# A change to a kernel

A Trainium2 kernel in raw Bass. Each change is traced through the code before it is run; then its result is given, and at the end why.

## The inputs

From the reference program:

~~~python
kernel_name = 'mk_prb_d2_jaxref_r8_8b8ce5'
~~~

The reference program's inputs, by name, type and shape:

~~~text
L0_attn_x: float32 [8, 512, 128]
L0_attn_w_qkv: float32 [384, 128]
L0_attn_b_qkv: float32 [384]
L0_attn_w_out: float32 [128, 128]
L0_attn_b_out: float32 [128]
L0_ffn_Ws1: float32 [128, 64]
L0_ffn_Ws2: float32 [64, 128]
L0_ffn_W1: float32 [8, 128, 64]
L0_ffn_W2: float32 [8, 64, 128]
L0_ffn_Wr: float32 [128, 8]
L1_attn_w_in: float32 [384, 128]
L1_attn_w_out: float32 [128, 128]
L1_attn_beta: float32 [16, 11]
L1_ffn_gamma_light: float32 [128]
L1_ffn_wq_light: float32 [128, 512]
L1_ffn_wkv_light: float32 [128, 1024]
L1_ffn_wo_light: float32 [512, 128]
L1_ffn_q_routing_token: float32 [128]
L1_ffn_kv_routing_token: float32 [128]
L1_ffn_gamma_heavy: float32 [128]
L1_ffn_wq_heavy: float32 [128, 512]
L1_ffn_wkv_heavy: float32 [1024, 128]
L1_ffn_wo_heavy: float32 [512, 128]
~~~

## The kernel

This version passes the check below. Parts that the changes do not touch are left out, as marked.

~~~python
import math
from contextlib import ExitStack
import concourse.bass as bass
from concourse import mybir
from concourse.alu_op_type import AluOpType as ALU
ACT = mybir.ActivationFunctionType
F32 = mybir.dt.float32
BF16 = mybir.dt.bfloat16
I32 = mybir.dt.int32
AX = mybir.AxisListType
P = 128
B, S, D = 8, 512, 128
T = S // P
H0, HD0 = 16, 8
NEG = -1e30
EPS = 1e-5
Q_PART = (0, 0, 1, 1, 0, 2)
K_PART = (0, 1, 0, 1, 2, 0)
ROW_POS = HD0 * len(Q_PART)
ROW_MAX = ROW_POS + 1
ROWS = ROW_MAX + 3
class Chain:
    def __init__(self, eng, sem, turn=0, per=0):
        self.eng, self.sem, self.base, self.per, self.n = eng, sem, turn * per, per, 0
    def __call__(self, ins, held=None):
        self.n += 1
        ins.then_inc(self.sem, 1)
        self.eng.wait_ge(self.sem, self.base + self.n)
        if held is not None:
            self.eng.sem_inc(held, 1)
    def close(self):
        assert self.per in (0, self.n), (self.per, self.n)
def inv_sqrt(dve, link, v, y, t, half):
    if half == 0:
        link(dve.tensor_scalar(y.bitcast(I32), v.bitcast(I32), 1, None, ALU.logical_shift_right))
        link(dve.tensor_scalar(y.bitcast(I32), y.bitcast(I32), -1.0, float(0x5F3759DF), ALU.mult, ALU.add))
    for _ in range(2):
        link(dve.tensor_tensor(t, y, y, ALU.mult))
        link(dve.scalar_tensor_tensor(t, t, -0.5, v, ALU.mult, ALU.mult))
        link(dve.scalar_tensor_tensor(y, t, 1.5, y, ALU.add, ALU.mult))
class Mem:
    def __init__(self, nc, ctx, phase=""):
        self.nc, self.ctx, self.phase, self.sems = nc, ctx, phase, []
    def sb(self, name, shape, dt=F32):
        return self.ctx.enter_context(self.nc.sbuf_tensor(self.phase + name, shape, dt))
    def sem(self, name):
        sem = self.ctx.enter_context(self.nc.semaphore(self.phase + name))
        self.sems.append(sem.num)
        return sem
LATE_LOADS = 11
BETA_FACTOR = (1.0, 1.0, 1.0, 4.0, 1.0, 4.0, 1.0, 4.0, 1.0, 8.0, 2.0)
ROOT2 = 2.0 ** 0.5
SQUARES = ((2, 1, ROOT2, 0.0), (4, 2, ROOT2, -ROOT2), (6, 3, 2.0 * ROOT2, 0.0), (8, 4, ROOT2, -ROOT2))
PRODUCTS = ((3, 2, -1.5, 1), (5, 2, -1.0, 3), (7, 4, -1.0, 3), (9, 6, -1.0, 3), (10, 4, -1.0, 6))
# ... lines 55 to 65 left out
        ps = g.ps
# ... lines 67 to 138 left out
        def _(pe):
            pe.wait_ge(ident_made, 1)
            pe.wait_ge(w_loaded, 80)
            for c in [*range(7), *range(8, 16)]:
                pe.transpose(ps[:, c // 4, (c % 4) * P:(c % 4 + 1) * P], nat[:, c, :], g.ident[:])
            pe.wait_ge(rep_made, 1)
            for r in range(4):
                ins = pe.transpose(ps[:, 4, r * P:(r + 1) * P], rep[:, r, :, :], g.ident[:])
            ins.then_inc(turned, 1)
# ... lines 148 to 172 left out
PRIME = 3
def upto(b, per, n):
    value = b * per + n + PRIME
    return max(value, 1) if isinstance(value, int) else value
def pipelined(eng, turn, plan):
    for i in range(-2, B):
        turn(i, plan(i >= 0, -1 <= i < B - 1, i < B - 2, i), i % 2)
MAX_UNITS = [(3, (h,)) for h in range(4)] + [(2, (h,)) for h in range(4)] + [(1, (0, 1)), (1, (2, 3)), (0, (0, 1, 2, 3))]
GROUPS = H0 // 4
N_MAX = GROUPS * len(MAX_UNITS)
EXP_UNITS = ([[(h, 0, 0)] for h in range(4)] + [[(h, 1, 0), (h, 3, 3 * P)] for h in range(4)]
             + [[(h, 2, 0), (h + 1, 2, 2 * P)] for h in (0, 2)])
N_GRP = len(EXP_UNITS)
N_EXP = GROUPS * N_GRP
SLOTS = 3
PT_SLOTS = 8
QUAD_ENDS = (3, 7, 9)
QUADS = len(QUAD_ENDS)
N_PV = GROUPS * QUADS
def quad_of(u):
    grp, u = divmod(u, N_GRP)
    return grp * QUADS + next(q for q, end in enumerate(QUAD_ENDS) if u <= end)
L0_AT = {"v": 1, "hidden": 3, "logits": 4.8, "max": (4, 47.5), "parts": 0.3, "minus_max": 2.92, "norm": (0.5, 2.5, 3.5, 4.6), "turn": 8.9,
         "lay_out": (26, 40.8), "project": (11.01, 18.9), "split": (1.54, 5), "weigh": 2.01, "scores": (-0.2, 40.5), "turn_out": 3.3,
         "out_turn": 46.1, "out_project": 48}
def l0_plan(p2, p1, front, i=None):
    at = {}
    def put(u, *step):
        at.setdefault(u, []).append(step)
    if p1:
        put(L0_AT["v"], "v"), put(L0_AT["hidden"], "hidden"), put(L0_AT["logits"], "logits")
        first, end = L0_AT["max"]
        step = (end - first) / N_MAX
        for k in range(N_MAX):
            put(first + k * step, "max", k)
        for grp in range(GROUPS):
            last = first + ((grp + 1) * len(MAX_UNITS) - 1) * step
            put(last + L0_AT["parts"], "parts", grp)
            put(last + L0_AT["minus_max"], "minus_max", grp)
    if front:
        [put(u, "norm", n) for n, u in enumerate(L0_AT["norm"])]
        put(L0_AT["turn"], "turn")
        [put(u, "lay_out", n) for n, u in enumerate(L0_AT["lay_out"])]
        for n, u in enumerate(L0_AT["project"]):
            put(u, "project", n)
            for x, d in enumerate(L0_AT["split"]):
                put(u + d, "split", n, x)
    if p2:
        first, end = L0_AT["scores"]
        step = (end - first) / N_EXP
        for u in range(N_EXP):
            put(first + u * step, "scores", u)
            if u % N_GRP in QUAD_ENDS:
                put(first + (u + L0_AT["weigh"]) * step, "weigh", quad_of(u))
        for grp in range(GROUPS):
            put(first + (N_GRP * (grp + 1) + L0_AT["turn_out"]) * step, "turn_out", grp)
        put(L0_AT["out_turn"], "out_turn"), put(L0_AT["out_project"], "out_project")
    return [step for u in sorted(at) for step in at[u]]
def layer0(nc, g, w):
    with ExitStack() as ctx:
        m = Mem(nc, ctx, "l0_")
        ps = g.ps
# ... lines 235 to 242 left out
        qS, kS = g.qS, g.kS
# ... lines 244 to 253 left out
        mT = m.sb("mT", [12, S], BF16)
        PT = m.sb("PT", [P, PT_SLOTS, S])
        OT = m.sb("OT", [P, S])
# ... lines 257 to 259 left out
        (xn_made, turned, xnT_made, qk_proj, full_made, rest_made, second_made, split, stored, laid, laid_late,
         v_proj, v_made, h_proj, relu, squared, l_proj, l_made, scored, maxed, m_made, m_turned, mT_made, mlaid,
         st_made, exped, pv_done, OT_made, OT_turned, o_made, o_turned, oT_made, acc_made, x_made, x_bias, xnT_kept) = loop_sems = tuple(
            m.sem(n) for n in (
                "xn_made turned xnT_made qk_proj full_made rest_made second_made split stored laid laid_late "
                "v_proj v_made h_proj relu squared l_proj l_made scored maxed m_made m_turned mT_made mlaid "
                "st_made exped pv_done OT_made OT_turned o_made o_turned oT_made acc_made x_made x_bias xnT_kept").split())
        rows_set, rows_laid, v_set, m_clear, bq_made, dch_pre, dch_post, held = (
            m.sem(n) for n in "rows_set rows_laid v_set m_clear bq_made dch_pre dch_post held".split())
        BANK_M, BANK_S, BANK_O = 7, 2, 5
        BANKS_MAX = (0, 1, 6)
        by_feature = nc.dram_tensor("by_feature", [2, 3, P, S], BF16).ap()
        LOADS = 2 * len(Q_PART) + 1
        EMPTIED = {"v": (v_made, 1), "hidden": (relu, 1), "logits": (l_made, 1), "minus_max": (mT_made, GROUPS),
                   "turn": (xnT_made, 1), "project": (full_made, 2), "turn_out": (o_made, GROUPS),
                   "out_turn": (oT_made, 1), "out_project": (x_made, 1)}
        AHEAD = {"v": 1, "hidden": 1, "logits": 1, "max": 1, "parts": 1, "minus_max": 1, "norm": 2, "turn": 2, "project": 2, "split": 2, "lay_out": 2,
                 "scores": 0, "weigh": 0, "turn_out": 0, "out_turn": 0, "out_project": 0}
        g.spent_sems = range(g.spent_sems.start, max(m.sems) + 1)
        block = ctx.enter_context(nc.Block())
        @block.sync
        def _(sp):
            for sem in loop_sems:
                sp.sem_inc(sem, PRIME)
            sp.wait_ge(rows_set, 4)
            for a in range(2):
                for rows, r, kind in [(kS[a], ROW_POS, 0), (qS[a], ROW_POS, 1)] + [(kS[a], ROW_MAX + c, 2) for c in range(3)]:
                    sp.dma_start(rows[r:r + 1, :, :], fixed[:, kind:kind + 1, :].to_broadcast([1, H0, S])).then_inc(rows_laid, 16)
            def turn(i, plan, a):
                for name, *idx in plan:
                    b = i + AHEAD[name]
                    n = idx[0] if idx else 0
                    if name == "minus_max":
                        sp.wait_ge(mT_made, upto(b, GROUPS, n + 1))
                        sp.dma_start(qS[1 - a][ROW_MAX:ROW_MAX + 3, 4 * n:4 * n + 4, :], mT[:]).then_inc(mlaid, 16)
                    elif name == "split" and idx[1] == 1:
                        sp.wait_ge(split, upto(b, 2, n + 1))
                        sp.wait_ge(laid, upto(b, 16 * LOADS, 0))
                        sp.wait_ge(laid_late, upto(b, 16 * LOADS, 0))
                        sp.dma_start(by_feature[n].rearrange("c p s -> p c s"), part[:, n, :, :]).then_inc(stored, 16)
                    elif name == "lay_out":
                        sp.wait_ge(stored, upto(b, 32, 32))
                        sp.sem_inc(held, 1)
                        sp.wait_ge(st_made, upto(b - 2, N_EXP, N_EXP // 2 * (n + 1)) if b >= 2 else 1)
                        half, landed = slice(n * H0 // 2, (n + 1) * H0 // 2), laid_late if n else laid
                        sp.dma_start(qS[a][ROW_MAX:ROW_MAX + 3, half, :], none[:].to_broadcast([3, H0 // 2, S])).then_inc(landed, 16)
                        for rows, side, parts in ((qS[a], 0, Q_PART), (kS[a], 1, K_PART)):
                            for r, c in enumerate(parts):
                                sp.dma_start(rows[HD0 * r:HD0 * r + HD0, half, :],
                                             by_feature[side, c].rearrange("(h d) s -> d h s", d=HD0)[:, half, :]).then_inc(landed, 16)
            pipelined(sp, turn, l0_plan)
            sp.wait_ge(mlaid, upto(B, 16 * GROUPS, 0))
        @block.gpsimd
        def _(pool):
# ... lines 314 to 318 left out
            pool.memset(mpart_full[:].bitcast(F32), 0.0).then_inc(m_clear, 1)
            pool.wait_ge(m_clear, 1)
            for a in range(2):
                pool.memset(va[a][:, :, :, HD0:32], 0.0).then_inc(v_set, 1)
            pool.wait_ge(v_set, 2)
            for a in range(2):
                pool.memset(va[a][:, :, :, HD0:HD0 + 1], 1.0).then_inc(v_set, 1)
            def turn(i, plan, a):
                for name, *idx in plan:
                    b = i + AHEAD[name]
                    n = idx[0] if idx else 0
                    if name == "hidden":
                        pool.wait_ge(relu, upto(b, 1, 1))
                        pool.wait_ge(acc_made, upto(b - 1, 1, 0))
                        pool.tensor_tensor(h2[1 - a][:], hr[:], hr[:], ALU.mult).then_inc(squared, 1)
                    elif name == "norm" and n == 3:
                        pool.wait_ge(xn_made, upto(b, 1, 1))
                        x_b = g.xs[:, bass.ds(b * T, T), :]
                        pool.tensor_tensor(x_b, x_b, g.bo[:].rearrange("p (a d) -> p a d", a=1).to_broadcast([P, T, P]),
                                           ALU.add).then_inc(x_bias, 1)
                    elif name == "turn":
                        pool.wait_ge(xnT_made, upto(b, 1, 1))
                        pool.sem_inc(held, 1)
                        pool.tensor_copy(g.xnT_all[:, bass.ds(b * S, S)], xnT[:]).then_inc(xnT_kept, 1)
            pipelined(pool, turn, l0_plan)
        @block.tensor
        def _(pe):
            pe.wait_ge(v_set, 4)
            def turn(i, plan, a):
                before = []
                for parts in {-2: (), -1: ((False, False, True),), B - 1: ((True, True, False),)}.get(
                        i, ((False, True, True), (True, True, True))):
                    name, *idx = [step for step in l0_plan(*parts) if step[0] in EMPTIED][-1]
                    before.append((name, i - 1 + AHEAD[name], idx[0] if idx else 0))
                for name, *idx in plan:
                    b = i + AHEAD[name]
                    n = idx[0] if idx else 0
                    if name in EMPTIED:
                        for last, of, k in before:
                            sem, per = EMPTIED[last]
                            pe.wait_ge(sem, upto(of, per, k + 1))
                        before = [(name, b, n)]
                    if name == "turn":
                        pe.wait_ge(xn_made, upto(b, 1, 1))
                        for t in range(T):
                            ins = pe.transpose(ps[:, BANK_M, t * P:(t + 1) * P], xn[:, t, :], g.ident[:])
                        ins.then_inc(turned, 1)
                    elif name == "project":
                        pe.wait_ge(xnT_made, upto(b, 1, 1))
                        pe.matmul(ps[:, BANK_M, :], lhsT=g.wt[:, n, :], rhs=xnT[:], start=True, stop=True).then_inc(qk_proj, 1)
# ... lines 369 to 380 left out
                    elif name == "max":
                        grp, u = divmod(n, len(MAX_UNITS))
                        qt, heads = MAX_UNITS[u]
                        N = (qt + 1) * P
                        if n == 0:
                            pe.wait_ge(rows_laid, 16 * 10)
                            pe.wait_ge(laid, upto(b, 16 * LOADS, 16 * LOADS))
                        if n == N_MAX // 2:
                            pe.wait_ge(laid_late, upto(b, 16 * LOADS, 16 * LOADS))
                        pe.wait_ge(maxed, upto(b, N_MAX, n - 2))
                        bank = BANKS_MAX[(b * N_MAX + n) % 3]
                        q, k = qS[1 - a], kS[1 - a]
                        for x, hh in enumerate(heads):
                            h = 4 * grp + hh
                            pe.matmul(ps[:, bank, x * N:(x + 1) * N], lhsT=q[:, h, qt * P:(qt + 1) * P],
                                      rhs=k[:, h, 0:N], start=x == 0, stop=False)
                        X = len(heads)
                        diagonals = ps[:, bank, 0:X * N].rearrange("p (x k) -> p x k", x=X)[:, :, N - P:N]
                        pe.matmul(diagonals, lhsT=g.identb[:], rhs=g.maskb[:, 0:1, :].to_broadcast([P, X, P]),
                                  start=False, stop=True).then_inc(scored, 1)
                    elif name == "minus_max":
                        pe.wait_ge(m_made, upto(b, GROUPS, n + 1))
                        for t in range(T):
                            ins = pe.transpose(ps[:, BANK_M, :].bitcast(BF16)[:, t * P:(t + 1) * P], mpart_full[:, t, :],
                                               g.identb[:])
                        ins.then_inc(m_turned, 1)
                    elif name == "scores":
                        grp, u = divmod(n, N_GRP)
                        if u == 0:
                            pe.wait_ge(mlaid, upto(b, 16 * GROUPS, 16 * (grp + 1)))
                        pe.wait_ge(exped, upto(b, N_EXP, n - SLOTS + 1))
                        for hh, kt, c in EXP_UNITS[u]:
# ... lines 413 to 417 left out
                        pe.matmul(diagonals, lhsT=g.identb[:], rhs=g.maskb[:, 1:2, :].to_broadcast([P, len(blocks), P]),
                                  start=False, stop=True).then_inc(st_made, 1)
                    elif name == "weigh":
                        grp, quad = divmod(n, QUADS)
                        end = grp * N_GRP + QUAD_ENDS[quad]
                        pe.wait_ge(exped, upto(b, N_EXP, end + 1))
                        if n == 0:
                            pe.wait_ge(v_made, upto(b, 1, 1))
                        if quad == 0:
                            pe.wait_ge(OT_made, upto(b, GROUPS, grp))
                        first = grp * N_GRP + (QUAD_ENDS[quad - 1] + 1 if quad else 0)
                        parts = [(kt, hh, u, c) for u in range(first, end + 1) for hh, kt, c in EXP_UNITS[u % N_GRP]]
# ... lines 430 to 433 left out
                    elif name == "turn_out":
                        pe.wait_ge(OT_made, upto(b, GROUPS, n + 1))
                        for t in range(T):
                            ins = pe.transpose(ps[:, BANK_M, t * P:(t + 1) * P], OT[:, t * P:(t + 1) * P], g.ident[:])
                        ins.then_inc(OT_turned, 1)
                    elif name == "out_turn":
                        pe.wait_ge(o_made, upto(b, GROUPS, GROUPS))
                        for t in range(T):
                            ins = pe.transpose(ps[:, BANK_M, t * P:(t + 1) * P], o[:, t, :], g.ident[:])
                        ins.then_inc(o_turned, 1)
                    elif name == "out_project":
                        pe.wait_ge(oT_made, upto(b, 1, 1))
                        pe.wait_ge(squared, upto(b, 1, 1))
                        for t in range(T):
                            out = ps[:, BANK_M, t * P:(t + 1) * P]
                            pe.matmul(out, lhsT=oT[:, t * P:(t + 1) * P], rhs=g.wt[:, 3, :], start=True, stop=False)
                            ins = pe.matmul(out, lhsT=h2[a][:, t * P:(t + 1) * P], rhs=g.ws2[:], start=False, stop=True)
                        ins.then_inc(acc_made, 1)
            pipelined(pe, turn, l0_plan)
        @block.scalar
        def _(act):
            act.mul(bq[:], g.bqkv[:, 0:1], HD0 ** -0.5).then_inc(bq_made, 1)
            act.wait_ge(bq_made, 1)
            def turn(i, plan, a):
                for name, *idx in plan:
                    b = i + AHEAD[name]
                    n = idx[0] if idx else 0
                    if name == "turn":
                        act.wait_ge(turned, upto(b, 1, 1))
                        act.wait_ge(l_proj, upto(b, 1, 0))
                        act.wait_ge(xnT_kept, upto(b, 1, 0))
                        act.copy(xnT[:], ps[:, BANK_M, :]).then_inc(xnT_made, 1)
                    elif name == "project":
                        act.wait_ge(qk_proj, upto(b, 2, n + 1))
                        act.wait_ge(rest_made, upto(b, 2, n))
                        act.wait_ge(stored, upto(b, 32, 16 * n - 16))
                        bias, scale = (bq[:], HD0 ** -0.5) if n == 0 else (g.bqkv[:, 1:2], 1.0)
                        act.activation(full[:], ps[:, BANK_M, :], ACT.Identity, bias=bias, scale=scale)
                        act.activation(part[:, n, 0, :], ps[:, BANK_M, :], ACT.Identity, bias=bias, scale=scale).then_inc(full_made, 1)
                    elif name == "split" and idx[1] == 0:
                        act.wait_ge(rest_made, upto(b, 2, n + 1))
                        act.copy(part[:, n, 1, :], rest[:]).then_inc(second_made, 1)
                    elif name == "hidden":
                        act.wait_ge(h_proj, upto(b, 1, 1))
                        act.wait_ge(squared, upto(b, 1, 0))
                        act.activation(hr[:], ps[:, BANK_M, :], ACT.Relu).then_inc(relu, 1)
                    elif name == "minus_max":
                        act.wait_ge(m_turned, upto(b, GROUPS, n + 1))
                        act.wait_ge(mlaid, upto(b, 16 * GROUPS, 16 * n))
                        act.copy(mT[:], ps[:, BANK_M, :].bitcast(BF16)[0:12, 0:S]).then_inc(mT_made, 1)
                    elif name == "scores":
                        act.wait_ge(st_made, upto(b, N_EXP, n + 1))
                        act.wait_ge(pv_done, upto(b, N_PV, quad_of(n - PT_SLOTS) + 1))
                        act.activation(PT[:, n % PT_SLOTS, :], ps[:, BANK_S + n % SLOTS, :], ACT.Exp).then_inc(exped, 1)
                    elif name == "weigh" and n % QUADS == QUADS - 1:
                        grp = n // QUADS
                        act.wait_ge(pv_done, upto(b, N_PV, n + 1))
                        act.wait_ge(OT_turned, upto(b, GROUPS, grp))
                        act.copy(OT[:], ps[:, BANK_O, :]).then_inc(OT_made, 1)
                    elif name == "out_turn":
                        act.wait_ge(o_turned, upto(b, 1, 1))
                        act.wait_ge(acc_made, upto(b, 1, 0))
                        act.copy(oT[:], ps[:, BANK_M, :]).then_inc(oT_made, 1)
            pipelined(act, turn, l0_plan)
        @block.vector
        def _(dve):
            chains = {}
            def turn(i, plan, a):
                link = chains.setdefault(i < 0, Chain(dve, dch_pre if i < 0 else dch_post))
                for name, *idx in plan:
                    b = i + AHEAD[name]
                    n = idx[0] if idx else 0
                    if name == "norm" and n == 0:
                        if b == 2:
                            dve.wait_ge(g.x_loaded, 16)
                        for t in range(T):
                            ins = dve.bn_stats(st[:, t, :], g.xs[:, bass.ds(b * T + t, 1), :])
                        link(ins, held)
                        for t in range(T):
                            ins = dve.bn_aggr(mv[:, t, :], st[:, t, :])
                        link(ins)
                        link(dve.tensor_scalar(rstd[:, 0, :], mv[:, :, 1], EPS, None, ALU.add))
                    elif name == "norm" and n < 3:
                        inv_sqrt(dve, link, rstd[:, 0, :], rstd[:, 1, :], rstd[:, 2, :], n - 1)
                    elif name == "norm":
                        dve.wait_ge(turned, upto(b, 1, 0))
                        for t in range(T):
# ... lines 521 to 523 left out
                    elif name == "split" and idx[1] == 0:
                        dve.wait_ge(full_made, upto(b, 2, n + 1))
                        dve.wait_ge(split, upto(b, 2, n))
                        dve.tensor_tensor(rest[:], full[:], part[:, n, 0, :], ALU.subtract).then_inc(rest_made, 1)
                    elif name == "split":
                        dve.wait_ge(second_made, upto(b, 2, n + 1))
                        dve.tensor_tensor(part[:, n, 2, :], rest[:], part[:, n, 1, :], ALU.subtract).then_inc(split, 1)
                    elif name == "v":
                        dve.wait_ge(v_set, 4)
# ... lines 533 to 543 left out
                    elif name == "max":
                        grp, u = divmod(n, len(MAX_UNITS))
                        qt, heads = MAX_UNITS[u]
                        if u == 0:
                            dve.wait_ge(m_made, upto(b, GROUPS, grp - 1))
                        dve.wait_ge(scored, upto(b, N_MAX, n + 1))
                        dve.tensor_reduce(mx[:, grp % 2, qt, heads[0]:heads[-1] + 1],
                                          ps[:, BANKS_MAX[(b * N_MAX + n) % 3], 0:len(heads) * (qt + 1) * P].rearrange("p (h k) -> p h k", h=len(heads)),
                                          AX.X, ALU.max).then_inc(maxed, 1)
                    elif name == "parts":
                        dve.wait_ge(maxed, upto(b, N_MAX, (n + 1) * len(MAX_UNITS)))
                        dve.wait_ge(m_turned, upto(b, GROUPS, n))
                        link(dve.tensor_copy(mpart[:, :, 0, :], mx[:, n % 2]))
                        link(dve.tensor_tensor(mrest[:], mx[:, n % 2], mpart[:, :, 0, :], ALU.subtract))
                        link(dve.tensor_copy(mpart[:, :, 1, :], mrest[:]))
                        dve.tensor_tensor(mpart[:, :, 2, :], mrest[:], mpart[:, :, 1, :], ALU.subtract).then_inc(m_made, 1)
                    elif name == "turn_out":
                        dve.wait_ge(OT_turned, upto(b, GROUPS, n + 1))
                        dve.wait_ge(o_turned, upto(b, 1, 0))
                        O = ps[:, BANK_M, :].rearrange("p (t h d) -> p t h d", t=T, h=4)
# ... lines 564 to 577 left out
def gates(nc, g):
    N = B * T
# ... lines 580 to 605 left out
        def _(act):
            act.wait_ge(topped, 1)
            act.activation(d[:, 1, :], d[:, 0, :], ACT.Exp).then_inc(exped, 1)
        @block.sync
        def _(sp):
            sp.wait_ge(g.late_loaded, 16 * LATE_LOADS)
        @block.gpsimd
        def _(pool):
            pool.sem_clear(g.spent_sems)
        @block.tensor
        def _(pe):
            pe.wait_ge(counted, 1)
            pe.matmul(g.ps[:, 0, 0:1], lhsT=g.ones[:], rhs=total[:], start=True, stop=True).then_inc(summed, 1)
# ... lines 619 to 621 left out
        ps = g.ps
# ... lines 623 to 632 left out
        def _(sp):
            for turns in (added, g_turned, gated, squared, y_made):
                sp.sem_inc(turns, 1)
        @block.gpsimd
        def _(pool):
            with pool.If(pool.value_load(g.any_gate[0:1, 0:1]) > 0):
                pool.memset(esel[:], 1.0).then_inc(e_set, 1)
                pool.wait_ge(e_set, 1)
                pool.affine_select(out=esel[:], in_=esel[:], compare_op=ALU.is_equal, fill=0.0, base=0,
                                   pattern=[[-2, 4], [-1, 2], [0, 64]], channel_multiplier=1).then_inc(e_set, 1)
# ... lines 643 to 667 left out
        def _(act):
            with act.If(act.value_load(g.any_gate[0:1, 0:1]) > 0):
                with act.Fori(0, B) as i:
                    act.wait_ge(g_turned, i + 2)
                    act.copy(gT[:], ps[0:8, 0, :]).then_inc(gT_made, 1)
                    for c in range(4):
                        act.wait_ge(h_made, i * 4 + c + 1)
                        act.wait_ge(gated, i * 4 + 1)
                        act.activation(r[:, c, :], ps[:, 1 + c % 2, :], ACT.Relu).then_inc(relu_made, 1)
# ... lines 677 to 693 left out
KEEP = (256, 128)
FETCH = tuple(min(k * 9.0 / 8.0, S) for k in KEEP)
N_ITERS = 50
INNER = 7
OUTER = (N_ITERS - 1) // INNER
CAP = 80.0
ROUTES = 2 * B
PICKS = KEEP[0] // 8
FILL_SLOTS = 5
TURN_SLOTS = 13
PICKED = {B - 4: 9, B - 3: 9, B - 2: 10, B - 1: PICKS - 28}
CUT_TURNS = B - 4
def routing_slots(i):
# ... lines 707 to 717 left out
        first = sum(count for turn, count in PICKED.items() if turn < i)
# ... lines 719 to 721 left out
    return [[(name, int(n)) for name, n in (step.split() for step in slot)] for slot in slots]
def over(steps, slots, end):
    spread, each = [], len(slots) / end
    for k, step in enumerate(steps):
        for slot in slots[int(k * each):int((k + 1) * each)] if k < end else ():
            spread.extend(slot)
        spread.append(step)
    return spread if end < len(steps) else spread + [step for slot in slots[int(end * each):] for step in slot]
FRONT = ([("turn_xn", 0), ("turn_xr", 0), ("cheb_k", 0), ("cheb_q", 0), ("cheb_v", 0)]
# ... lines 731 to 733 left out
COST = {"sum_keys": 0.75, "cheb_project": 0.5, "kv": 0}
GAPS = {"scores": 4, "turned_scores": 3, "weigh": 2, "turn_out": 2, "project_out": 0.4}
BESIDE = {(0, "turned_scores"): [("keys", 0)], (0, "weigh"): [("keys", 1)], (0, "turn_out"): [("keys", 2), ("queries", 0)],
          (1, "scores"): [("keys", 3), ("queries", 1)], (1, "turned_scores"): [("keys", 4), ("queries", 2)],
          (1, "weigh"): [("queries", 3)], (1, "turn_out"): [("queries", 4)],
          (3, "scores"): [("norm", 0)], (3, "turn_out"): [("norm", 1)]}
def l1_plan(windows, front, norm, i):
    if i == B - 1:
        return last_l1_plan()
    return l1_turn_plan(windows, front, norm, i)
def l1_turn_plan(windows, front, norm, i):
    pieces = list(FRONT) if front else []
    each = sum(COST.get(name, 1) for name, _ in FRONT) / (T * sum(GAPS.values()))
# ... lines 747 to 764 left out
def last_l1_plan():
    order = ["scores 0", "scores 1", "pick", "turned_scores 0", "weigh 0", "turned_scores 1", "scores 2", "turn_out 0", "project_out 0",
             "pick", "weigh 1", "turned_scores 2", "scores 3", "turn_out 1", "project_out 1", "pick", "pick", "place 0", "weigh 2",
             "turned_scores 3", "turn_out 2", "project_out 2", "place 1", "weigh 3", "turn_out 3", "project_out 3"]
    picks = iter(range(PICKS - PICKED[B - 1], PICKS))
    steps = [step.split() if step != "pick" else ("pick", next(picks)) for step in order]
    assert next(picks, None) is None
    return [(name, int(n)) for name, n in steps]
def layer1(nc, g):
    HL, HDL = 8, 64
    with ExitStack() as ctx:
        m = Mem(nc, ctx, "l1_")
        ps = g.ps
# ... lines 778 to 798 left out
        PT = m.sb("PT", [P, 2, S])
# ... lines 800 to 803 left out
        E = m.sb("E", [P, 64])
# ... lines 805 to 812 left out
        var, rstd, norm, fine, tmp = (ob[:, 2, k * B * T:(k + 1) * B * T] for k in range(5))
# ... lines 814 to 838 left out
        Y_COLS = slice(384, 512)
        PER = {"sum_keys": T, "cheb_out": 3, "cheb_project": 4, "local_q": 4, "local_k": 4, "local_v": 4}
        DONE = {"turn_xn": xn_turned, "turn_xr": xr_turned, "cheb_k": k_proj, "cheb_q": q_proj, "cheb_v": v_proj,
                "local_q": lq_proj, "local_k": lk_proj, "local_v": lv_proj, "sum_keys": kv_prod, "cheb_out": c_out,
                "cheb_project": c_proj}
        EMPTIED = {"turn_xn": (xnT_made, 1), "turn_xr": (xlT_made, 1), "cheb_k": (raw_made, 2), "cheb_q": (raw_made, 2),
# ... lines 845 to 859 left out
        def batch_of(i, name):
            return i + (2 if name == "norm" else 1 if name in DONE or name in ("keys", "queries", "kv") else 0)
        def score_banks(i, n):
            return 4 if i == B - 1 and n % 2 else 0
        def turn_bank(i):
            return 6 if i == B - 1 else 0
        def key_tile(order):
            return tk[:, order, :, :].rearrange("p t d -> p (t d)")
        def query_tile(order):
            return tq[:, order, :]
# ... lines 870 to 876 left out
            def turn(i, plan, a):
                for name, n in plan:
                    if name == "fetch":
                        sp.wait_ge(s_stored, 16 * B)
                        sp.dma_start(s[:], g.s_dram.rearrange("r b (e n) -> (r b e) n", e=8)).then_inc(s_loaded, 16)
                    elif name == "score":
                        sp.wait_ge(score_made, 1)
                        sp.dma_start(g.sc_dram.rearrange("r (e n) -> (r e) n", e=8), E[:]).then_inc(score_out, 16)
                        sp.wait_ge(score_out, 16)
                        sp.dma_start(sc[:], g.sc_dram).then_inc(score_in, 16)
            pipelined(sp, turn, l1_plan)
        @block.gpsimd
        def _(pool):
            pool.memset(tk[:, 0, :, :], 1.0).then_inc(ones_set, 1)
            pool.memset(tq[:, 0, :], 1.0).then_inc(ones_set, 1)
            for a in range(2):
                pool.memset(lv[a][:], 1.0).then_inc(ones_set, 1)
            pool.memset(minus[:], -ROOT2).then_inc(ones_set, 1)
# ... lines 895 to 1055 left out
        def _(act):
            def square(t, n, squared):
                order, of, scale, bias = SQUARES[n]
                act.activation(t(order), t(of), ACT.Square, bias=minus[:] if bias else 0.0, scale=scale).then_inc(squared, 1)
# ... lines 1060 to 1067 left out
            def turn(i, plan, a):
                nxt = 1 - a
                for name, n in plan:
                    b = batch_of(i, name)
                    if name in DONE:
                        full = ps[:, bank_of[name, n], :]
                        if name not in ("sum_keys", "cheb_out", "cheb_project", "local_v"):
                            act.wait_ge(DONE[name], upto(b, PER.get(name, 1), n + 1))
                    if name == "turn_xn":
                        act.wait_ge(q_proj, upto(b, 1, 0))
# ... lines 1078 to 1138 left out
        def _(dve):
# ... lines 1140 to 1167 left out
            def turn(i, plan, a):
                nxt = 1 - a
                link = chains.setdefault(i < 0, Chain(dve, dch_pre if i < 0 else dch_post))
                for name, n in plan:
# ... lines 1172 to 1187 left out
                    elif name == "cheb_k":
                        dve.wait_ge(raw_made, upto(b, 2, 1))
                        dve.wait_ge(kv_prod, upto(b, T, 0))
                        dve.tensor_scalar(tk[:, 1, :, :].rearrange("p t d -> p (t d)"), raw[:, 1, :], 1.0, -1.0,
                                          ALU.min, ALU.max).then_inc(tk1, 1)
                    elif name == "cheb_q":
                        dve.wait_ge(raw_made, upto(b, 2, 2))
                        dve.wait_ge(c_out, upto(b, 3, 0))
                        dve.tensor_scalar(tq[:, 1, :], raw[:, 0, :], 1.0, -1.0, ALU.min, ALU.max).then_inc(tq1, 1)
                    elif name == "keys" and n > 0:
                        for x in ((0,), (1,), (2,), (3, 4))[n - 1]:
# ... lines 1199 to 1216 left out
                        def k(order):
                            return kvT[:, order, :]
                        def shared(order, times):
                            return kvT[:, order:order + 1, :].to_broadcast([P, times, 32])
# ... lines 1221 to 1260 left out
                    elif name == "weigh":
                        dve.wait_ge(pv_done, upto(b, T, n + 1))
                        dve.wait_ge(o_turned, upto(b, T, n))
                        O = ps[:, 2:4, 0:4 * (HDL + 1)].rearrange("p b (c d) -> p b c d", c=4)
# ... lines 1265 to 1280 left out
                    elif name == "spread" and n == 0:
                        dve.wait_ge(s_loaded, 16)
                        dve.tensor_reduce(col[:, MX:MX + 1], s[:], AX.X, ALU.max).then_inc(rmax_made, 1)
                    elif name == "spread":
                        dve.wait_ge(max_turned, 1)
# ... lines 1286 to 1338 left out
FILLS = [("gather", 0), ("turn_pick", 0), ("turn_xg", 0), ("kept_q", 0), ("kept_k", 0), ("kept_k", 1), ("kept_v", 0), ("kept_v", 1),
         ("scatter", 0)]
def heavy_plan(attend, front, pick, i):
    order = ["scores 0", "scores 1", "gather 0", "turn_pick 0", "turn_xg 0", "turned_scores 0", "turned_scores 1",
             "pick 0", "kept_q 0", "weigh 0", "weigh 1", "kept_k 0", "kept_k 1", "turn_out 0", "kept_v 0",
             "project_out 0", "kept_v 1", "scatter 0"]
    mine = {"gather": front, "turn_xg": front, "turn_pick": front, "kept_q": front, "kept_k": front, "kept_v": front, "pick": pick}
    steps = [(name, int(n)) for name, n in (step.split() for step in order)]
    return [(name, n) for name, n in steps if mine.get(name, attend)]
def heavy(nc, g, out):
    HL, HDL = 8, 64
    NK, NQ = KEEP
    KT = NK // P
    with ExitStack() as ctx:
        m = Mem(nc, ctx, "hv_")
        ps = g.ps
# ... lines 1355 to 1364 left out
        PT = m.sb("PT", [P, 2, KT, S])
# ... lines 1366 to 1375 left out
        dch_pre, dch_post, held, ones_set, stored = (m.sem(n) for n in "dch_pre dch_post held ones_set stored".split())
        Y_COLS = slice(384, 512)
        BANK = {fill: 6 + k % 2 for k, fill in enumerate(FILLS)}
        DONE = {"gather": (gathered, xg_made, 1), "turn_xg": (xg_turned, xgT_made, 1), "turn_pick": (pick_turned, pickT_made, 1),
# ... lines 1380 to 1382 left out
        def batch_of(i, name):
            return i + (2 if name == "pick" else 1 if name != "scatter" and name in DONE else 0)
        @block.sync
        def _(sp):
            for sem in loop_sems:
                sp.sem_inc(sem, PRIME)
            def turn(i, plan, a):
                for name, n in plan:
                    b = batch_of(i, name)
                    if name == "scatter":
                        sp.wait_ge(x_made, upto(b, 1, 1))
                        sp.dma_start(out[bass.ds(b, 1)].rearrange("b (t p) d -> p (b t) d", p=P),
                                     g.xs[:, bass.ds(b * T, T), :]).then_inc(stored, 16)
            pipelined(sp, turn, heavy_plan)
            sp.wait_ge(stored, 16 * B)
        @block.gpsimd
        def _(pool):
            for a in range(2):
                pool.memset(v[a][:], 1.0).then_inc(ones_set, 1)
# ... lines 1402 to 1490 left out
            def turn(i, plan, a):
                nxt = 1 - a
                for name, n in plan:
                    b = batch_of(i, name)
                    if name in ("gather", "turn_xg", "kept_q", "kept_k"):
                        done, _, per = DONE[name]
                        act.wait_ge(done, upto(b, per, n + 1))
                        full = ps[:, BANK[name, n], :]
                    if name == "gather":
                        act.wait_ge(xg_turned, upto(b, 1, 0))
                        act.wait_ge(v_made, upto(b, 2, 0))
                        kept = full[:, 0:(KT + 1) * (D + 1)].rearrange("p (c d) -> p c d", d=D + 1)
                        act.copy(wk[:], kept[:, 0:KT, D])
                        act.copy(xg[:].rearrange("p (c d) -> p c d", d=D), kept[:, :, 0:D]).then_inc(xg_made, 1)
                    elif name == "turn_xg":
                        act.wait_ge(v_proj, upto(b, 2, 0))
                        act.activation(xgT[:], full[:, 0:NK + NQ], ACT.Identity, bias=0.0, scale=g.gh[:]).then_inc(xgT_made, 1)
                    elif name == "kept_q":
                        act.wait_ge(scored, upto(b - 1, 2, 0))
                        act.mul(q[nxt][:], full.rearrange("p (c n) -> p c n", c=4), HDL ** -0.5).then_inc(q_made, 1)
                    elif name == "kept_k":
                        act.copy(k[nxt][:, 2 * n:2 * n + 2, :], full.rearrange("p (c n) -> p c n", c=2)).then_inc(k_made, 1)
                    elif name == "turned_scores":
                        act.wait_ge(st_made, upto(b, 2, n + 1))
                        act.wait_ge(pv_done, upto(b - 1, 2, n + 1))
                        act.activation(PT[:, n], ps[:, 2 * n:2 * n + 2, :], ACT.Exp).then_inc(exped, 1)
                    elif name == "turn_out":
                        act.wait_ge(o_turned, upto(b, 1, 1))
                        act.wait_ge(y_done, upto(b, 1, 0))
                        act.copy(oT[:], ps[:, 0, :]).then_inc(oT_made, 1)
                    elif name == "project_out":
                        act.wait_ge(y_done, upto(b, 1, 1))
                        act.wait_ge(scattered, upto(b, 1, 0))
                        act.copy(y[:], ps[:, 5, Y_COLS]).then_inc(y_made, 1)
            pipelined(act, turn, heavy_plan)
        @block.vector
        def _(dve):
            dve.wait_ge(ones_set, 2)
            chains = {}
            def turn(i, plan, a):
                nxt = 1 - a
                link = chains.setdefault(i < 0, Chain(dve, dch_pre if i < 0 else dch_post))
                for name, n in plan:
                    b = batch_of(i, name)
                    if name == "pick":
                        dve.wait_ge(pick_turned, upto(b, 1, 0))
                        for t in range(T):
                            dve.tensor_scalar(pick[:, t, 0:NK], g.iota[:], g.place[:, t, bass.ds(b, 1)], None, ALU.is_equal)
                            ins = dve.tensor_scalar(pick[:, t, NK:NK + NQ], g.iota[:, 0:NQ], g.place[:, t, bass.ds(b + B, 1)],
                                                    None, ALU.is_equal)
                        ins.then_inc(picked, 1)
                    elif name == "turn_pick":
                        dve.wait_ge(pick_turned, upto(b, 1, 1))
                        dve.wait_ge(scattered, upto(b - 1, 1, 0))
                        dve.tensor_copy(pickT[nxt][:], ps[:, BANK[name, n], :]).then_inc(pickT_made, 1)
                    elif name == "kept_v":
                        dve.wait_ge(v_proj, upto(b, 2, n + 1))
                        dve.wait_ge(xg_made, upto(b, 1, 1))
                        dve.wait_ge(pv_done, upto(b - 1, 2, 0))
                        dve.tensor_scalar(v[nxt][:, n, :, 0:HDL], ps[:, BANK[name, n], :].rearrange("p (h d) -> p h d", h=HL),
                                          wk[:, n:n + 1], None, ALU.mult).then_inc(v_made, 1)
                    elif name == "scores":
                        dve.wait_ge(scored, upto(b, 2, n + 1))
                        dve.wait_ge(below_made, upto(b - 1, 2, n + 1))
                        scores = ps[:, 2 * n:2 * n + 2, :].rearrange("p b (c k) -> p (b c) k", c=2)
                        mine = mx[:, 4 * n:4 * n + 4]
                        link(dve.tensor_reduce(mine, scores, AX.X, ALU.max))
                        dve.wait_ge(st_made, upto(b - 1, 2, n + 1))
                        dve.tensor_tensor(below[:, n], scores, mine.rearrange("p (h a) -> p h a", a=1).to_broadcast([P, 4, NK]),
                                          ALU.subtract).then_inc(below_made, 1)
                    elif name == "weigh":
                        dve.wait_ge(pv_done, upto(b, 2, n + 1))
                        if n == 0:
                            dve.wait_ge(o_turned, upto(b, 1, 0))
                        O = ps[:, 4 + n, 0:4 * (HDL + 1)].rearrange("p (c d) -> p c d", c=4)
                        link(dve.reciprocal(rsum[:, n, :], O[:, :, HDL]))
                        dve.tensor_tensor(o[:, :, n, :], O[:, :, 0:HDL],
                                          rsum[:, n, :].rearrange("p (c a) -> p c a", a=1).to_broadcast([P, 4, HDL]),
                                          ALU.mult).then_inc(o_made, 1)
                    elif name == "scatter":
                        dve.wait_ge(scattered, upto(b, 1, 1))
                        for t in range(T):
                            x_t = g.xs[:, bass.ds(b * T + t, 1), :]
                            ins = dve.scalar_tensor_tensor(
                                x_t, ps[:, BANK[name, n], t * P:(t + 1) * P].rearrange("p (a d) -> p a d", a=1),
                                g.weight[:, t, bass.ds(b + B, 1)], x_t, ALU.mult, ALU.add)
                        ins.then_inc(x_made, 1)
            pipelined(dve, turn, heavy_plan)
            dve.wait_ge(x_made, upto(B, 1, 0))
class Shared:
    def __init__(self, nc, ctx):
        m = Mem(nc, ctx)
        self.ps = ctx.enter_context(nc.psum_tensor("ps", [P, 8, 512], F32))
# ... lines 1584 to 1600 left out
        self.logits = m.sb("logits", [P, B * T, 8])
# ... lines 1602 to 1609 left out
        self.s_dram = nc.dram_tensor("s_dram", [2, B, S], F32).ap()
        self.sc_dram = nc.dram_tensor("sc_dram", [2 * B, S], F32).ap()
# ... lines 1612 to 1624 left out
_INS = ['L0_attn_x', 'L0_attn_w_qkv', 'L0_attn_b_qkv', 'L0_attn_w_out', 'L0_attn_b_out', 'L0_ffn_Ws1', 'L0_ffn_Ws2',
# ... lines 1626 to 1628 left out
def kernel(**inputs):
# ... lines 1630 to 1634 left out
    for name in _INS:
        a = _np.ascontiguousarray(inputs[name])
        arrays[f"in_{name}_dram"] = a
        args[name] = nc.dram_tensor(f"in_{name}_dram", a.shape, mybir.dt.from_np(a.dtype), kind="ExternalInput").ap()
    out = nc.dram_tensor("out_0_dram", (B, S, D), F32, kind="ExternalOutput").ap()
# ... lines 1640 to 1643 left out
~~~

## The check

Each version is built for the chip and then run in the instruction-level simulator with its race detector on. The run must end, and the outputs must be finite and agree with the reference within bounds. A version can fail by a data race, a semaphore race, a deadlock, NaN or inf, wrong values, a read of memory that it has not written, or a refusal by the build. The simulator fills memory that was never written with NaN and refuses most reads of bytes that still belong to an earlier tile. The race detector takes semaphore waits and drains, with what follows from them, as order. Queue order serves between TensorE's matmuls and transposes, except in the row-tile case below; on another engine it does not order a compute instruction's write after an earlier compute instruction's read, whatever the distance. It also counts as data races, when nothing orders them, two engines on one PSUM bank and 32-partition quadrant, reads included; two matmuls from different row tiles of one tiling mode into one bank and quadrant; and two Pool instructions in which different Q7 cores both read or both write the same 16 partitions, the cores being counted from each operand's start partition. A wait on an engine's compute instruction covers its earlier compute instructions. Most reads of SBUF or PSUM bytes last written under another tensor's name are refused, padding included.

## Change 1, to the kernel above

~~~diff
--- before.py
+++ after.py
@@ -192,23 +192,32 @@
 def quad_of(u):
     grp, u = divmod(u, N_GRP)
     return grp * QUADS + next(q for q, end in enumerate(QUAD_ENDS) if u <= end)
-L0_AT = {"v": 1, "hidden": 3, "logits": 4.8, "max": (4, 47.5), "parts": 0.3, "minus_max": 2.92, "norm": (0.5, 2.5, 3.5, 4.6), "turn": 8.9,
+L0_AT = {"v": 1, "hidden": 3, "logits": 4.8, "max": (2.5, 46), "parts": 0.3, "minus_max": 2.92, "norm": (0.5, 2.5, 3.5, 4.6), "turn": 8.9,
          "lay_out": (26, 40.8), "project": (11.01, 18.9), "split": (1.54, 5), "weigh": 2.01, "scores": (-0.2, 40.5), "turn_out": 3.3,
          "out_turn": 46.1, "out_project": 48}
+AHEAD = {"v": 1, "hidden": 1, "logits": 1, "norm": 2, "turn": 2, "project": 2, "split": 2, "lay_out": 2,
+         "scores": 0, "weigh": 0, "turn_out": 0, "out_turn": 0, "out_project": 0}
+def ahead(name, idx):
+    if name == "max":
+        return 1 if idx[0] < N_MAX // 2 else 0
+    if name in ("parts", "minus_max"):
+        return 1 if idx[0] < GROUPS // 2 else 0
+    return AHEAD[name]
 def l0_plan(p2, p1, front, i=None):
     at = {}
     def put(u, *step):
         at.setdefault(u, []).append(step)
     if p1:
         put(L0_AT["v"], "v"), put(L0_AT["hidden"], "hidden"), put(L0_AT["logits"], "logits")
-        first, end = L0_AT["max"]
-        step = (end - first) / N_MAX
-        for k in range(N_MAX):
-            put(first + k * step, "max", k)
-        for grp in range(GROUPS):
-            last = first + ((grp + 1) * len(MAX_UNITS) - 1) * step
-            put(last + L0_AT["parts"], "parts", grp)
-            put(last + L0_AT["minus_max"], "minus_max", grp)
+    first, end = L0_AT["max"]
+    step = (end - first) / N_MAX
+    for half, wanted in ((1, p2), (0, p1)):
+        for k in range(N_MAX // 2) if wanted else ():
+            put(first + (k + (1 - half) * N_MAX // 2) * step, "max", half * N_MAX // 2 + k)
+        for j in range(GROUPS // 2) if wanted else ():
+            last = first + ((j + 1 + (1 - half) * GROUPS // 2) * len(MAX_UNITS) - 1) * step
+            put(last + L0_AT["parts"], "parts", half * GROUPS // 2 + j)
+            put(last + L0_AT["minus_max"], "minus_max", half * GROUPS // 2 + j)
     if front:
         [put(u, "norm", n) for n, u in enumerate(L0_AT["norm"])]
         put(L0_AT["turn"], "turn")
@@ -273,8 +282,6 @@
         EMPTIED = {"v": (v_made, 1), "hidden": (relu, 1), "logits": (l_made, 1), "minus_max": (mT_made, GROUPS),
                    "turn": (xnT_made, 1), "project": (full_made, 2), "turn_out": (o_made, GROUPS),
                    "out_turn": (oT_made, 1), "out_project": (x_made, 1)}
-        AHEAD = {"v": 1, "hidden": 1, "logits": 1, "max": 1, "parts": 1, "minus_max": 1, "norm": 2, "turn": 2, "project": 2, "split": 2, "lay_out": 2,
-                 "scores": 0, "weigh": 0, "turn_out": 0, "out_turn": 0, "out_project": 0}
         g.spent_sems = range(g.spent_sems.start, max(m.sems) + 1)
         block = ctx.enter_context(nc.Block())
         @block.sync
@@ -287,11 +294,11 @@
                     sp.dma_start(rows[r:r + 1, :, :], fixed[:, kind:kind + 1, :].to_broadcast([1, H0, S])).then_inc(rows_laid, 16)
             def turn(i, plan, a):
                 for name, *idx in plan:
-                    b = i + AHEAD[name]
+                    b = i + ahead(name, idx)
                     n = idx[0] if idx else 0
                     if name == "minus_max":
                         sp.wait_ge(mT_made, upto(b, GROUPS, n + 1))
-                        sp.dma_start(qS[1 - a][ROW_MAX:ROW_MAX + 3, 4 * n:4 * n + 4, :], mT[:]).then_inc(mlaid, 16)
+                        sp.dma_start(qS[b % 2][ROW_MAX:ROW_MAX + 3, 4 * n:4 * n + 4, :], mT[:]).then_inc(mlaid, 16)
                     elif name == "split" and idx[1] == 1:
                         sp.wait_ge(split, upto(b, 2, n + 1))
                         sp.wait_ge(laid, upto(b, 16 * LOADS, 0))
@@ -325,7 +332,7 @@
                 pool.memset(va[a][:, :, :, HD0:HD0 + 1], 1.0).then_inc(v_set, 1)
             def turn(i, plan, a):
                 for name, *idx in plan:
-                    b = i + AHEAD[name]
+                    b = i + ahead(name, idx)
                     n = idx[0] if idx else 0
                     if name == "hidden":
                         pool.wait_ge(relu, upto(b, 1, 1))
@@ -346,12 +353,11 @@
             pe.wait_ge(v_set, 4)
             def turn(i, plan, a):
                 before = []
-                for parts in {-2: (), -1: ((False, False, True),), B - 1: ((True, True, False),)}.get(
-                        i, ((False, True, True), (True, True, True))):
-                    name, *idx = [step for step in l0_plan(*parts) if step[0] in EMPTIED][-1]
-                    before.append((name, i - 1 + AHEAD[name], idx[0] if idx else 0))
+                if i > -2:
+                    name, *idx = [step for step in l0_plan(i > 0, i <= B - 1, i < B - 1) if step[0] in EMPTIED][-1]
+                    before.append((name, i - 1 + ahead(name, idx), idx[0] if idx else 0))
                 for name, *idx in plan:
-                    b = i + AHEAD[name]
+                    b = i + ahead(name, idx)
                     n = idx[0] if idx else 0
                     if name in EMPTIED:
                         for last, of, k in before:
@@ -389,7 +395,7 @@
                             pe.wait_ge(laid_late, upto(b, 16 * LOADS, 16 * LOADS))
                         pe.wait_ge(maxed, upto(b, N_MAX, n - 2))
                         bank = BANKS_MAX[(b * N_MAX + n) % 3]
-                        q, k = qS[1 - a], kS[1 - a]
+                        q, k = qS[b % 2], kS[b % 2]
                         for x, hh in enumerate(heads):
                             h = 4 * grp + hh
                             pe.matmul(ps[:, bank, x * N:(x + 1) * N], lhsT=q[:, h, qt * P:(qt + 1) * P],
@@ -456,7 +462,7 @@
             act.wait_ge(bq_made, 1)
             def turn(i, plan, a):
                 for name, *idx in plan:
-                    b = i + AHEAD[name]
+                    b = i + ahead(name, idx)
                     n = idx[0] if idx else 0
                     if name == "turn":
                         act.wait_ge(turned, upto(b, 1, 1))
@@ -501,7 +507,7 @@
             def turn(i, plan, a):
                 link = chains.setdefault(i < 0, Chain(dve, dch_pre if i < 0 else dch_post))
                 for name, *idx in plan:
-                    b = i + AHEAD[name]
+                    b = i + ahead(name, idx)
                     n = idx[0] if idx else 0
                     if name == "norm" and n == 0:
                         if b == 2:
~~~

### Trace

1. Hunks in order.
 - `L0_AT["max"]` goes from (4, 47.5) to (2.5, 46). `AHEAD` moves to module level without max, parts and minus_max. `ahead(name, idx)` is new. `l0_plan` places max 22..43 and parts/minus_max 2, 3 under `p2` (batch i), and max 0..21 and parts/minus_max 0, 1 under `p1` (batch i+1).
 - The `AHEAD` inside `layer0` is removed.
 - SP: `ahead`, and `qS[b % 2]` in the minus_max DMA.
 - Pool: `ahead`.
 - PE: `ahead`; `before` is rebuilt from one `l0_plan(i > 0, i <= B - 1, i < B - 1)`. This feeds the waits that protect PSUM bank 7.
 - PE max: `qS[b % 2], kS[b % 2]`.
 - ACT and DVE: `ahead`.

2. Does each batch get all 44 max units, once and in order? Turn -2 has neither p1 nor p2. Turn -1 has p1: batch 0, n 0..21. Turn 0 has p2: batch 0, n 22..43 from position 2.5, then batch 1, n 0..21 from 2.5 + 22*0.98864 = 24.25. Turn 7 has p2 only: batch 7, n 22..43. The running number b*44+n therefore rises by one, so `BANKS_MAX[(b * N_MAX + n) % 3]` and `pe.wait_ge(maxed, upto(b, N_MAX, n - 2))` keep their meaning: three units back has been reduced before the bank is rewritten.

3. Are the buffers right? For n < 22, b = i+1 and b % 2 = 1 - a as before. For n >= 22, b = i and b % 2 = a. Python gives -1 % 2 = 1, but max in turn -1 has b = 0, so index 0, which is 1 - a with a = 1. Turn -2's layout wrote `qS[a]` with a = 0 for batch 0. The indices agree.

4. Does a layout overwrite heads that are still to be maximised? In turn i, lay_out 0 sits at 26 and writes heads 0..7 of buffer a for batch i+2. Batch i's max on those heads ran in turn i-1. SP waits for `st_made` at 20 of batch i, and PE issued those maxima before those scores; matmuls complete in program order. lay_out 1 at 40.8 writes heads 8..15 after `st_made` 40, while the last max of batch i is at 2.5 + 21*0.98864 = 23.26. That is closed by the `st_made` wait.

5. Do the maxima arrive before the scores that use them? The score step is 40.7/40 = 1.0175. Group 2 starts at 20.15 and group 3 at 30.3. The minus_max positions are 12.39 + 2.92 = 15.3 and 23.26 + 2.92 = 26.18. Groups 0 and 1 of the next batch get theirs at 37.06 and 47.93 of the preceding turn. SP issues minus_max 3 after lay_out 0 (26), which needs scores 19, at 19.13 on PE; scores 30 comes later still. No cycle appears here. `pe.wait_ge(mlaid, upto(b, 16 * GROUPS, 16 * (grp + 1)))` still guards the read, and ACT's `mlaid` wait before rewriting mT keeps one DMA in flight.

6. Is mx kept until it is split? Group 0 of batch b waits `m_made` at 4b-1 (plus PRIME), which is group 2 of batch b-1, the last user of mx[:, 0]. parts 2 in turn i is at 12.69 and waits for `m_turned` of group 1, whose transpose is at 47.93 in turn i-1. The producer precedes it in every queue.

7. Is `before` right for every turn? It must name the last EMPTIED step of turn i-1, whose plan is (i-1 >= 0, -1 <= i-1 < B-1, i-1 < B-2).
 - i = 0: new arguments (False, True, True); turn -1 had the same. Last is minus_max 1 at 47.93, batch -1+1 = 0, wait 2+3 = 5 on `mT_made`. Right.
 - i = 3: (True, True, True). Last is out_project at 48, batch 2, `x_made`. Right.
 - i = 7: (True, True, False), out_project of batch 6. Right.
 - i = -1: new arguments are (False, True, True), but turn -2 had (False, False, True). The lower bound of p1 is not reproduced: `i <= B - 1` holds for -1. The removed code had `-1: ((False, False, True),)`.

8. What does PE then wait for in turn -1? The invented last step is ("minus_max", 1), and `ahead` gives 1, so `of` = -2 + 1 = -1. The wait is `mT_made >= upto(-1, 4, 2)` = -4 + 2 + 3 = 1. SP primes `mT_made` with `sp.sem_inc(sem, PRIME)` to 3, so the wait passes with no work done by ACT. The real last step of turn -2 is project 1 at 18.9, batch 0, for which the old code waited `full_made >= upto(0, 2, 2)` = 5.

9. Which accesses does this leave unordered? Turn -2 ends on PE with `pe.matmul(ps[:, BANK_M, :], lhsT=g.wt[:, n, :], ...)`, n = 1, incrementing `qk_proj`. ACT then reads bank 7 twice: `act.activation(full[:], ps[:, BANK_M, :], ...)` and the `part[:, n, 0, :]` one with `.then_inc(full_made, 1)`. PE's next EMPTIED step in turn -1 is "v" at 1; norm at 0.5 has no PE work. Its matmul lines are left out, but EMPTIED lists "v" in the same chain, and the other banks are taken: 0, 1, 6 by max, 2..4 by scores, 5 by weigh. So it writes bank 7.

10. Could another wait cover ACT's reads? `xnT_made` for batch 0 is incremented by ACT before project 0, so it covers neither project read. `v_set` comes from Pool. `v_made` of batch 0 follows the v matmul itself. A `full_made` wait among the left-out v lines would duplicate the `before` chain, and no printed line suggests one. Queue order on PE says nothing about ACT's reads. Afterwards the chain repairs itself: hidden waits `v_made`, and DVE reached v after its split steps, which waited for `full_made`.

11. How does it show? PE issues v immediately after project 1, while ACT must still wait for `qk_proj`, `rest_made` and `stored`, then read 512 columns twice. ACT's read and PE's write share bank 7 in all quadrants. The Trainium skill's PSUM page says that a TensorE write and a ScalarE read in one bank and quadrant at once is a collision, and the write also overwrites the K projection. Wrong values could follow, but the unordered pair exists on every schedule and the detector meets it first.

12. Weighing: the split of the max work itself holds on banks, buffers and counts. The `before` entry for i = -1 is the one fault, met very early in layer 0. The sole uncertainty is the unseen v lines. The forecast is a data race on PSUM bank 7 between PE's v projection and ACT's reads of the second projection.

Verdict before the run: it fails with a data race (chance of passing: 6 in 100).

### Result

The version failed with a data race.

~~~text
PsumBankConflict: PSUM bank conflict (core 0): Activation READ(ps) and the earlier PE WRITE(ps) both use PSUM bank 7, partitions 0-31, and nothing orders them: the earlier instruction is PE instruction #29 and engine Activation is only synchronized with PE instructions through #25.
Prior Instruction I-713 :  PE Matmult out=[dt.float32@ps_set+3968:[[4096, 128], [1, 128]]] in=[dt.float32@wt_set+256:[[896, 128], [1, 128]], dt.float32@l0_xnT_set+384:[[512, 128], [1, 128]]] start_tensor_calc=True stop_tensor_calc=True tile_size=(128, 128) tile_position=(0, 0)  update:S[l0_v_proj]++1
Current Instruction I-4499 : ACT Activation wait:S[l0_stored]>=3 out=[dt.float32@l0_full_set:[[512, 128], [1, 512]]] in=[dt.float32@ps_set+3584:[[4096, 128], [1, 512]], dt.float32@bqkv_set+1:[[3, 128], [1, 1]], 1, 0] func=ActivationFunctionType.Identity 
~~~

## Trying a fix

Step 7 found this fault. PE #29, updating `l0_v_proj` at 3968 = 7*512 + 384, writes the v projection in bank 7. I-4499's `l0_stored` >= 3 marks ACT's project 1 read from 3584. The repair must restore p1's lower bound.

~~~diff
--- before.py
+++ after.py
@@ -355,5 +355,5 @@
                 before = []
                 if i > -2:
-                    name, *idx = [step for step in l0_plan(i > 0, i <= B - 1, i < B - 1) if step[0] in EMPTIED][-1]
+                    name, *idx = [step for step in l0_plan(i > 0, 0 <= i <= B - 1, i < B - 1) if step[0] in EMPTIED][-1]
                     before.append((name, i - 1 + ahead(name, idx), idx[0] if idx else 0))
                 for name, *idx in plan:
~~~

For i = -1 the last emptied step becomes project 1 of batch 0, so PE waits `full_made` >= 5 before v, after both of ACT's reads. From i = 0 on the plan is unchanged. The awaited increment needs only turn -2 work, so no cycle is added. The remaining risk is a second fault of the moved maxima, in the left-out lines or the slot order; the buffers, counts and `mlaid` order recounted from the code hold. Chance of passing: 90 in 100.

The patched version failed with a semaphore race.

~~~text
SemaphoreRace: Activation (I-4513) waits for semaphore $122 l0_stored >= 19, which can be met by SP (I-236) (incremented it to 19) and also by SP (I-240) (incremented it to 35): on hardware the wait may pass after either.
~~~

### A second try, on top of the first

The first fault is gone; one that it hid shows. I-4513 is ACT's project 0 of batch 1: 32*1 + 16*0 - 16 + 3 = 19. SP's I-236 and I-240 are batch 0's two stores, to 19 and 35. No wait on `stored` separates them. Before the change, PE's max 0 at 4 waited for `laid`, whose DMAs follow SP's wait for both stores, and project 0 at 11.01 followed it. The new `L0_AT["max"]` and split put max 0 at 24.25, so that order is lost in turn -1. The repair must make ACT's wait count both earlier stores. With 0 for `16 * n - 16` it asks 35 for batch 1; project 1 already asks this. The next store follows SP's `stored` wait in `lay_out`, hence both counted increments. Other printed `laid`, `laid_late` and `mlaid` waits keep their order.

~~~diff
--- before.py
+++ after.py
@@ -473,5 +473,5 @@
                         act.wait_ge(qk_proj, upto(b, 2, n + 1))
                         act.wait_ge(rest_made, upto(b, 2, n))
-                        act.wait_ge(stored, upto(b, 32, 16 * n - 16))
+                        act.wait_ge(stored, upto(b, 32, 0))
                         bias, scale = (bq[:], HD0 ** -0.5) if n == 0 else (g.bqkv[:, 1:2], 1.0)
                         act.activation(full[:], ps[:, BANK_M, :], ACT.Identity, bias=bias, scale=scale)
~~~

Each project now waits for both stores of the batch before, and the following store is issued only after SP has waited for those same two, so no uncounted increment can satisfy it early. For batch 0 the value is the primed 3. Both awaited stores are issued in the preceding turn, at 16.01 and 23.9, so no cycle is expected. The remaining risk is another order that rested on the early max 0 in a line left out. Chance of passing: 88 in 100.

The patched version passed the check.

The pass confirms the patched version, which was not run on a chip. Both faults are cured. The `stored` hunk was never run without the bound. It gives up one overlap that change 1 alone would have allowed: project 0 now waits for the second store too, though of `part` it rewrites only `part[:, 0, 0, :]`. Before change 1 the `laid` wait held it behind both stores anyway. A semaphore per half would keep the overlap, so the second try's "must" was too strict: the wait need not count both stores if they do not share a semaphore. The first forecast checked `mlaid` but missed `stored`.

## Why change 1 failed

Before the change, the removed entry for turn -1 named project 1 of batch 0, and PE waited for `full_made` at 5 before v. A chip would be harmed without that order (not run). By the Trainium skill's PSUM page, a TensorE write against a ScalarE read in one bank and quadrant at once is a hardware error. Even without simultaneous access, an early v write replaces the K projection that ACT still has to read.

The second rule: an increment that a wait did not count is safe if it is ordered after the wait, or after the increments that the wait counted. The second store was ordered after neither. By the Trainium skill's DMA page, engines of two DMAs in flight on one semaphore can fill the count together, so the first store may still be reading `part` when ACT rewrites it. Before the change the early max 0 made this harmless in another way: through `laid` it put the completion of both stores before ACT's wait.

The trace in hindsight. The forecast of the first failure was right, and steps 7 and 8 decided it. Steps 9, 10 and 12 rested on left-out v lines, with bank 7 inferred by exclusion; the first message settles that doubt by printing the v matmul at `ps_set+3968`.

Step 11 lists `stored` among ACT's waits; its value is upto(0, 32, 0) = 3, met by priming, so the real waits there are `qk_proj` and `rest_made`.

Step 12 calls the `before` entry the one fault and the unseen v lines the sole uncertainty, and the second run refutes both: the waits and slots that decide the second fault are all printed. Steps 4 and 5 check what the moved maxima need, not what their early `laid` wait had ordered for ACT. The patched version needed both lines.

To carry over. When a table of special cases for the previous turn is replaced by one formula, evaluate it at the first turns against the plan the pipeline really passed. Where such a wait must follow real work, check also that its value exceeds the primed one; a first-turn wait with nothing before it may rightly be met by priming. When steps with waits are moved later, look for waits on other engines that relied on the order they gave, above all on a semaphore that two DMAs share.
